# A change to a kernel

A Trainium2 kernel in raw Bass. Each change is traced through the code before it is run; then its result is given, and at the end why.

## The inputs

From the reference program:

~~~python
kernel_name = 'mk_vit_tower_d1_tok_img768_r4_e8acd8'
~~~

The reference program's inputs, by name, type and shape:

~~~text
x: float32 [64, 3, 224, 224]
L0_tok_freq_weight_h: float32 [16]
L0_tok_freq_weight_w: float32 [9]
L0_tok_proj_w: float32 [192, 432]
L0_tok_proj_b: float32 [192]
L0_tok_cls_token: float32 [1, 1, 192]
L0_tok_position_embeddings: float32 [1, 197, 192]
L0_attn_A_re: float32 [192, 64]
L0_attn_A_im: float32 [192, 64]
L0_attn_B_mat: float32 [192, 64]
L0_attn_C_mat: float32 [192, 64]
L0_attn_delta: float32 [192]
L0_ffn_router_w: float32 [192, 8]
L0_ffn_w_gate: float32 [8, 192, 192]
L0_ffn_w_up: float32 [8, 192, 192]
L0_ffn_w_down: float32 [8, 192, 192]
L0_ffn_ws_gate: float32 [192, 768]
L0_ffn_ws_up: float32 [192, 768]
L0_ffn_ws_down: float32 [768, 192]
L0_ffn_sg_w: float32 [192, 1]
L0_ffn_sg_b: float32 [1]
~~~

## The kernel

This version passes the check below. Parts that the changes do not touch are left out, as marked.

~~~python
from contextlib import ExitStack
import numpy as np
import concourse.bass as bass
from concourse import mybir
F32 = mybir.dt.float32
F16 = mybir.dt.float16
U32 = mybir.dt.uint32
ALU = mybir.AluOpType
ACT = mybir.ActivationFunctionType
B, C, IMG, P = 64, 3, 224, 16
SIDE = IMG // P
NPATCH = SIDE * SIDE
HALF = NPATCH // 2
SEQ = NPATCH + 1
D = 192
DH = D // 2
KH, KW = P, P // 2 + 1
NFREQ = KH * KW
FCH = NFREQ // 2
NST = 64
E, HE, HS = 8, 192, 768
EPS = 1e-5
SCALE = 16.0
GI = 4
NG = B // GI
GT = GI * NPATCH
ROWS = 128
NX = 18
NSLOT = 6
QG, RQ = 4, 32
KA, KB = 15, 14
KL = KA * KB
CG = 8
NCG = D // CG
TC = NPATCH
DQ = DH // 2
SKIP = KL - SEQ
RW = SKIP + 1 + HALF + TC
AREA = max(2 * NSLOT * GT, NPATCH * DQ)
NEARLY = AREA // (CG * TC)
NTOK = B * SEQ
BT, NT = 512, 4
LAST_NT = 3
NBLK = NTOK // BT + 1
LAST_START = NTOK - LAST_NT * 128
FIRST_IMAGES = 16
NSH = HS // 128
XW = 2 * D
RX = XW + 8
W_SHARED = 4 * HS + NSH * D
W_EXPERT = 4 * HE + 2 * D
W_COLS = W_SHARED + E * W_EXPERT
UNIT = BT
CAP = NTOK + UNIT
FILL = E * CAP
NFILL = 3
XROWS = FILL + NFILL * UNIT
OUT_ROWS = NTOK + UNIT
NTILE = (NBLK - 1) * NT + LAST_NT
HELD = NPATCH * DQ // D
NOWHERE = 1 << 22
NU = 60
MAX_UNITS = 2 * NTOK // UNIT + E
MIN_UNITS = -(-2 * NTOK // UNIT)
def pixel_fold():
    pairs, selfs = [], []
    for r in range(P):
        for s in range(P):
            q = ((-r) % P, (-s) % P)
            if q == (r, s):
                selfs.append((r, s))
            elif (r, s) < q:
                pairs.append(((r, s), q))
    first = [p for p, _ in pairs] + selfs[:2]
    second = [q for _, q in pairs] + selfs[:2]
    return first, second, len(pairs), selfs[2:]
def dft_constants():
    first, _, npairs, rest = pixel_fold()
    kh, kw = np.meshgrid(np.arange(KH), np.arange(KW), indexing="ij")
    kh, kw = kh.reshape(-1), kw.reshape(-1)
    def col(p):
        return np.cos(2 * np.pi * ((kh * p[0] + kw * p[1]) % P) / P) / P
    fa = np.stack([col(p) * (1.0 if n < npairs else 0.5) for n, p in enumerate(first)], 1)
    fx = np.zeros((NFREQ, C, ROWS))
    for c in range(C):
        for rep in range(3):
            for k, p in enumerate(rest):
                for j in range(QG):
                    fx[:, c, RQ * j + rep * 6 + c * 2 + k] = col(p)
    fa = fa.reshape(2, FCH, ROWS).transpose(1, 0, 2)
    fx = fx.reshape(2, FCH, C, ROWS).transpose(1, 0, 2, 3)
    return np.ascontiguousarray(fa, np.float32), np.ascontiguousarray(fx, np.float32)
def pixel_slots(area):
    at = [area[:, n * GT:(n + 1) * GT] for n in range(2 * NSLOT)]
    return at[0::2], at[1::2]
def load_pixels(sp, io, x_in, area, g, c):
    xa, xb = pixel_slots(area)
    n = C * g + c
    for dst, src in ((xa, "xa"), (xb, "xb")):
        sp.dma_start(dst[n % NSLOT], io[src][g, :, c]).then_inc(x_in[n % NSLOT], 16)
def pieces_of(region, shapes):
    views, at = [], 0
    for shape in shapes:
        size = int(np.prod(shape))
        flat = region[:, at:at + size]
        if len(shape) == 2:
            flat = flat.rearrange("p (a d) -> p a d", a=shape[0])
        elif len(shape) == 3:
            flat = flat.rearrange("p (k a d) -> p k a d", k=shape[0], a=shape[1])
        views.append(flat)
        at += size
    assert at <= region.shape[1]
    return views
def toeplitz_slots(area):
    size = CG * TC
    return [area[0:HALF + 1, i * size:(i + 1) * size].rearrange("p (q c t) -> p q c t", q=2, c=CG // 2)
            for i in range(NEARLY)]
def load_toeplitz(queue, taps, tile, n, landed):
    queue.dma_start(tile[0:HALF].rearrange("p q c t -> p (q c) t"),
                    bass.AP(taps.tensor, n * (CG * RW) + SKIP + 1, [(1, HALF), (RW, CG), (1, TC)])).then_inc(landed, 16)
    queue.dma_start(tile[HALF:HALF + 1].rearrange("p q c t -> p (q c) t"),
                    bass.AP(taps.tensor, n * (CG * RW) + SKIP, [(RW * D, 1), (RW, CG), (1, TC)])).then_inc(landed, 16)
def embed(nc, io, u, area, taps, resid, mixed, consts, early_in):
    with ExitStack() as ctx:
        def sb(name, shape, dt=F32):
            return ctx.enter_context(nc.sbuf_tensor(name, shape, dt))
        def sem(name):
            return ctx.enter_context(nc.semaphore(name))
        free = [u[:, k, b:b + B // 4].rearrange("p b d -> p (b d)") for k in range(2) for b in (B // 2, 3 * B // 4)]
        ssm, v, p, q, t1, t2, t4, t8, t14, ta, tb = pieces_of(
            free[0], ((5, DH), (2, DH), (2, DH), (4, DH)) + ((2, DH),) * 7)
        zqd, = pieces_of(free[1], ((2, DH, KB),))
        zq = zqd.rearrange("p k d b -> p k b d")[:, :, ::-1]
        sr, si = pieces_of(free[2], ((2, KA // 2, DH),) * 2)
        zpd, = pieces_of(free[3], ((2, DH, KA),))
        zp = zpd.rearrange("p k d a -> p k a d")[:, :, ::-1]
        fa, pw, pws, freq, fw = pieces_of(free[3], ((2, ROWS), (2, C, D), (2, C, D), (2, 2), (2,)))
        fx, = pieces_of(free[2], ((2, C, ROWS),))
        w_hi = sb("w_hi", [ROWS, C + 1, D], F16)
        w_lo = sb("w_lo", [ROWS, C, D], F16)
        w_x = sb("w_x", [ROWS, D], F16)
        signs = sb("signs", [ROWS, 2])
        kf = sb("kf", [CG * KA, NCG, CG * KB])
        zero = sb("zero", [DH, RW - KL])
        cl = sb("cl", [3, 2, D])
        hc = sb("hc", [3, D])
        cst = sb("cst", [3, 6])
        cmv = sb("cmv", [3, 2])
        cve = sb("cve", [3, 1])
        crs = sb("crs", [3, 1])
        uc = sb("uc", [3, D])
        k0 = sb("k0", [1, D])
        yc = sb("yc", [1, D])
        xa, xb = pixel_slots(area)
        xe = [sb(f"xe{i}", [ROWS, GT]) for i in range(2)]
        xh = [sb(f"xh{i}", [ROWS, C, GT], F16) for i in range(2)]
        xl = [sb(f"xl{i}", [ROWS, C, GT], F16) for i in range(2)]
        eh = [sb(f"eh{i}", [ROWS, GT], F16) for i in range(2)]
        es = [sb(f"es{i}", [ROWS, GT], F16) for i in range(2)]
        add = sb("add", [HALF, 2, D])
        pos = sb("pos", [HALF, 2, D])
        h = [sb(f"h{i}", [HALF, GI, 2, D]) for i in range(2)]
        st = sb("st", [HALF, GI * 2, 6])
        mv = [sb(f"mv{i}", [HALF, GI * 2, 2]) for i in range(2)]
        mhalf = sb("mhalf", [HALF, GI * 2, 1])
        eps = sb("eps", [HALF, GI * 2, 1])
        none = sb("none", [HALF, GI * 2, 1])
        ve = sb("ve", [HALF, GI * 2, 1])
        mr = sb("mr", [HALF, GI * 2, 1])
        rs = [sb(f"rs{i}", [HALF, GI * 2, 1]) for i in range(2)]
        nb = [sb(f"nb{i}", [HALF, GI * 2, 1]) for i in range(2)]
        ps = ctx.enter_context(nc.psum_tensor("ps", [128, 2 * GI, 512], F32))
        psw = ps[:, GI:GI + 2, 0:2 * D]
        psk = [ps[0:CG * KA, i * GI:(i + 1) * GI, 2 * D:2 * D + CG * KB] for i in range(2)]
        names = ("loaded_w", "loaded_a", "loaded_c", "pos_in", "pws_ready", "wps_ready", "whi_ready", "w_ready",
                 "hc_ready", "cmv_ready", "cve_ready", "crs_ready", "uc_ready", "vector_done", "powers_ready",
                 "kf_ready", "zero_ready", "taps_out", "k0_in", "yc_ready", "out_done",
                 "add_ready", "folded", "xh_ready", "xl_ready", "eh_ready", "es_ready", "tokens_ready",
                 "h_ready", "stats_ready", "mv_ready", "ve_ready", "rs_ready", "mr_ready", "nb_ready", "const_ready",
                 "u_ready", "h_out0", "h_out1")
        s = {name: sem(name) for name in names}
        x_in = [sem(f"x_in{i}") for i in range(NSLOT)]
        e_in = [sem(f"e_in{i}") for i in range(2)]
        KG, NK = 5, NCG // GI
        block = ctx.enter_context(nc.Block())
        @block.sync
        def _(sp):
            def load_rest(m):
                sp.dma_start(xe[m % 2][:], io["xe"][m]).then_inc(e_in[m % 2], 16)
            def taps_rows():
                for i in range(CG):
                    dst = bass.AP(taps.tensor, i * RW, [(KB, KA), (CG * RW, NCG), (1, KB)])
                    sp.dma_start(dst, kf[i * KA:(i + 1) * KA, :, i * KB:(i + 1) * KB]).then_inc(s["taps_out"], 16)
            def taps_first():
                with nc.allow_non_contiguous_dma(reason="one tap of each channel"):
                    for n in range(2):
                        for q in range(2):
                            rows = taps[n * DH:(n + 1) * DH, KL - 1].rearrange("(g q c) -> q g c", q=2, c=CG // 2)
                            dst = k0[:, n * DH + q * DQ:n * DH + (q + 1) * DQ]
                            sp.dma_start(dst.rearrange("p (g c) -> p g c", c=CG // 2),
                                         rows[q:q + 1]).then_inc(s["k0_in"], 16)
            for dst, src in ((freq, "freq"), (pw, "pw"), (fa, "fa"), (fx, "fx")):
                sp.dma_start(dst[0:FCH], io[src][:]).then_inc(s["loaded_w"], 16)
            for n in range(C):
                load_pixels(sp, io, x_in, area, 0, n)
            load_rest(0)
            for n in range(C, NSLOT):
                load_pixels(sp, io, x_in, area, n // C, n % C)
            load_rest(1)
            sp.wait_ge(s["zero_ready"], 1)
            for n in range(2):
                sp.dma_start(taps[n * DH:(n + 1) * DH, KL:RW], zero[:]).then_inc(s["taps_out"], 16)
            for g in range(NG):
                if g % QG == 0 and g >= 2 * QG:
                    sp.wait_ge(s["es_ready"], g // QG - 1)
                    load_rest(g // QG)
                for c in range(C):
                    n = C * g + c
                    if n >= NSLOT:
                        sp.wait_ge(s["xl_ready"], n - NSLOT + 1)
                        load_pixels(sp, io, x_in, area, g, c)
            sp.wait_ge(s["kf_ready"], NK)
            taps_rows()
            sp.wait_ge(s["uc_ready"], 1)
            sp.dma_start(u[HALF:HALF + 1, 0], uc[0:1].unsqueeze(1).to_broadcast([1, B, D])).then_inc(s["out_done"], 16)
            sp.dma_start(resid.rearrange("(b l) d -> l b d", l=SEQ)[0:1],
                         hc[0:1, :].unsqueeze(1).to_broadcast([1, B, D])).then_inc(s["out_done"], 16)
            sp.wait_ge(s["taps_out"], 16 * (2 + CG))
            taps_first()
            sp.wait_ge(s["xl_ready"], C * NG)
            for n, tile in enumerate(toeplitz_slots(area)):
                load_toeplitz(sp, taps, tile, n, early_in[n])
            sp.wait_ge(s["yc_ready"], 1)
            for c in range(4):
                sp.dma_start(mixed[c].rearrange("(b l) d -> l b d", l=SEQ)[0:1],
                             yc[0:1, c * DQ:(c + 1) * DQ].unsqueeze(1).to_broadcast([1, B, DQ])
                             ).then_inc(s["out_done"], 16)
            sp.wait_ge(s["out_done"], 16 * 6)
        @block.scalar
        def _(act):
            act.dma_start(ssm, io["ssm"][:]).then_inc(s["loaded_a"], 16)
            act.dma_start(cl[:], io["cls"][:]).then_inc(s["loaded_c"], 16)
            act.dma_start(signs[:], io["signs"][:]).then_inc(s["loaded_c"], 16)
            act.dma_start(add[:], io["pos"][0]).then_inc(s["pos_in"], 16)
            act.dma_start(pos[:], io["pos"][1]).then_inc(s["pos_in"], 16)
            def split(g):
                for c in range(C):
                    n = C * g + c
                    act.wait_ge(s["folded"], n + 1)
                    if g >= 2 and c == 0:
                        act.wait_ge(s["tokens_ready"], GI * (g - 1))
                    nc.scalar.copy(xh[g % 2][:, c], xa[n % NSLOT][:]).then_inc(s["xh_ready"], 1)
            def rest_high(m):
                act.wait_ge(e_in[m % 2], 16 * (m // 2 + 1))
                nc.scalar.copy(eh[m % 2][:], xe[m % 2][:]).then_inc(s["eh_ready"], 1)
            def store(g):
                act.wait_ge(s["h_ready"], GI * (g + 1))
                rows = resid.rearrange("(b l) d -> b l d", l=SEQ)[GI * g:GI * (g + 1), 1:SEQ]
                for k in range(2):
                    act.dma_start(rows[:, k * HALF:(k + 1) * HALF].rearrange("b l d -> l b d"),
                                  h[g % 2][:, :, k]).then_inc(s[f"h_out{g % 2}"], 16)
            def normal(g):
                act.wait_ge(s["nb_ready"], g + 1)
                if g == NG // 2:
                    act.wait_ge(s["powers_ready"], 1)
                if g == 3 * NG // 4:
                    act.wait_ge(s["tokens_ready"], GI * (KG + NK))
                for n in range(2 * GI):
                    last = nc.scalar.activation(u[0:HALF, n % 2, GI * g + n // 2], h[g % 2][:, n // 2, n % 2],
                                                ACT.Identity, bias=nb[g % 2][:, n], scale=rs[g % 2][:, n])
                last.then_inc(s["u_ready"], 1)
            def taps_out_of(r):
                act.wait_ge(s["h_ready"], GI * (KG + r + 1))
                nc.scalar.copy(kf[:, r * GI:(r + 1) * GI], psk[(KG + r) % 2]).then_inc(s["kf_ready"], 1)
            act.wait_ge(s["wps_ready"], 1)
            nc.scalar.copy(w_hi[:].rearrange("p (i c) e -> p i (c e)", i=2), psw).then_inc(s["whi_ready"], 1)
            for step in range(NG + 3):
                if step < NG and step % QG == 0:
                    rest_high(step // QG)
                if step < NG:
                    split(step)
                if 0 <= step - 2 < NG:
                    store(step - 2)
                if 0 <= step - 3 < NG:
                    normal(step - 3)
                if 0 <= step - 2 - KG < NK:
                    taps_out_of(step - 2 - KG)
                if step >= NG:
                    for name in (("w_r", "ident", "tri"), ("iota", "sgb"), ("ids", "ctab"))[step - NG]:
                        act.dma_start(consts[name][:], io[name][:]).then_inc(consts["in"], 16)
            for i in range(2):
                act.wait_ge(s[f"h_out{i}"], 16 * NG)
        @block.gpsimd
        def _(pool):
            def low(g):
                for c in range(C):
                    n = C * g + c
                    pool.wait_ge(s["xh_ready"], n + 1)
                    nc.gpsimd.tensor_tensor(xl[g % 2][:, c], xa[n % NSLOT][:], xh[g % 2][:, c],
                                            ALU.subtract).then_inc(s["xl_ready"], 1)
            def rstd(g):
                i = g % 2
                pool.wait_ge(s["mv_ready"], g + 1)
                if g >= 1:
                    pool.wait_ge(s["rs_ready"], g)
                nc.gpsimd.tensor_tensor(ve[:], mv[i][:, :, 1:2], eps[:], ALU.add).then_inc(s["ve_ready"], 1)
                pool.wait_ge(s["ve_ready"], g + 1)
                if g >= 2:
                    pool.wait_ge(s["u_ready"], g - 1)
                nc.gpsimd.tensor_tensor(rs[i][:], ve[:], mhalf[:], ALU.pow).then_inc(s["rs_ready"], 1)
                pool.wait_ge(s["rs_ready"], g + 1)
                if g >= 1:
                    pool.wait_ge(s["nb_ready"], g)
                nc.gpsimd.tensor_tensor(mr[:], mv[i][:, :, 0:1], rs[i][:], ALU.mult).then_inc(s["mr_ready"], 1)
                pool.wait_ge(s["mr_ready"], g + 1)
                nc.gpsimd.tensor_tensor(nb[i][:], none[:], mr[:], ALU.subtract).then_inc(s["nb_ready"], 1)
            nc.gpsimd.memset(zero[:], 0.0).then_inc(s["zero_ready"], 1)
            nc.gpsimd.memset(mhalf[:], -0.5).then_inc(s["const_ready"], 1)
            nc.gpsimd.memset(eps[:], EPS).then_inc(s["const_ready"], 1)
            nc.gpsimd.memset(none[:], 0.0).then_inc(s["const_ready"], 1)
            pool.wait_ge(s["const_ready"], 3)
            pool.wait_ge(s["cmv_ready"], 1)
            nc.gpsimd.tensor_scalar(cve[:], cmv[:, 1:2], EPS, None, ALU.add).then_inc(s["cve_ready"], 1)
            pool.wait_ge(s["cve_ready"], 1)
            nc.gpsimd.tensor_tensor(crs[:], cve[:], mhalf[0:3, 0], ALU.pow).then_inc(s["crs_ready"], 1)
            for step in range(NG + 3):
                if 0 <= step - 3 < NG:
                    rstd(step - 3)
                if step < NG:
                    low(step)
        @block.tensor
        def _(pe):
            pe.wait_ge(s["pws_ready"], 1)
            for c in range(C):
                for k in range(2):
                    nc.tensor.matmul(psw[:, c // 2, (c % 2) * D:(c % 2 + 1) * D], fa[0:FCH, k, :], pws[0:FCH, k, c, :],
                                     start=(k == 0), stop=(k == 1))
            for c in range(C):
                for k in range(2):
                    last = nc.tensor.matmul(psw[:, 1, D:2 * D], fx[0:FCH, k, c, :], pws[0:FCH, k, c, :],
                                            start=(c == 0 and k == 0), stop=(c == C - 1 and k == 1))
            last.then_inc(s["wps_ready"], 1)
            def tap_products(g, m):
                half, n = divmod((g - KG) * GI + m, NCG // 2)
                part = slice(half * NST, (half + 1) * NST)
                ch = slice(n * CG, (n + 1) * CG)
                for k in range(2):
                    last = nc.tensor.matmul(psk[g % 2][:, m], zpd[part, k, ch].rearrange("n d a -> n (d a)"),
                                            zqd[part, k, ch].rearrange("n d b -> n (d b)"),
                                            start=(k == 0), stop=(k == 1))
                return last
            for g in range(NG):
                i, j = g % 2, g % QG
                p = slice(RQ * j, RQ * j + NX)
                if g == 0:
                    pe.wait_ge(s["w_ready"], 1)
                pe.wait_ge(s["xl_ready"], C * g + C)
                pe.wait_ge(s["es_ready"], g // QG + 1)
                for m in range(GI):
                    bank = GI * i + m
                    if g >= 2:
                        pe.wait_ge(s["h_ready"], GI * (g - 2) + m + 1)
                    if m == 0 and KG <= g - 2 < KG + NK:
                        pe.wait_ge(s["kf_ready"], g - 1 - KG)
                    if m == 0 and g == KG:
                        pe.wait_ge(s["powers_ready"], 1)
                    for k in range(2):
                        out = ps[0:HALF, bank, k * D:(k + 1) * D]
                        t = slice((2 * m + k) * HALF, (2 * m + k + 1) * HALF)
                        for c in range(C):
                            nc.tensor.matmul(out, xh[i][:, c, t], w_hi[:, c], start=(c == 0), stop=False)
                            nc.tensor.matmul(out, xh[i][:, c, t], w_lo[:, c], start=False, stop=False)
                            nc.tensor.matmul(out, xl[i][:, c, t], w_hi[:, c], start=False, stop=False)
                        last = nc.tensor.matmul(out, es[g // QG % 2][p, t], w_x[p], start=False, stop=True)
                    if KG <= g < KG + NK:
                        last = tap_products(g, m)
                    last.then_inc(s["tokens_ready"], 1)
        @block.vector
        def _(dve):
# ... lines 380 to 384 left out
            def tt(o, a, b, op):
                step(nc.vector.tensor_tensor(o, a, b, op))
# ... lines 387 to 482 left out
                    dve.wait_ge(s["tokens_ready"], GI * g + m + 1)
                    nc.vector.scalar_tensor_tensor(
                        out=h[i][:, m].rearrange("p k d -> p (k d)"), in0=ps[0:HALF, GI * i + m, 0:2 * D],
                        scalar=1.0 / SCALE, in1=add[:].rearrange("p k d -> p (k d)"),
                        op0=ALU.mult, op1=ALU.add).then_inc(s["h_ready"], 1)
                dve.wait_ge(s["h_ready"], GI * (g + 1))
                if g >= 1:
                    dve.wait_ge(s["mv_ready"], g)
                for n in range(2 * GI):
                    last = nc.vector.bn_stats(st[:, n], h[i][:, n // 2, n % 2])
                last.then_inc(s["stats_ready"], 1)
                dve.wait_ge(s["stats_ready"], g + 1)
                if g >= 2:
                    dve.wait_ge(s["nb_ready"], g - 1)
                for n in range(2 * GI):
                    last = nc.vector.bn_aggr(mv[i][:, n], st[:, n])
                last.then_inc(s["mv_ready"], 1)
            dve.wait_ge(s["loaded_a"], 16)
            tt(v[:, 0], are, dl, ALU.mult)
            tt(v[:, 1], aim, dl, ALU.mult)
            step(nc.vector.tensor_scalar(v, v, 1.0 / 16, None, ALU.mult))
            order = 8
            step(nc.vector.tensor_scalar(p, v, 1.0 / order, None, ALU.mult))
            step(nc.vector.tensor_scalar(p[:, 0], p[:, 0], 1.0, None, ALU.add))
            dve.wait_ge(s["loaded_w"], 64)
            step(nc.vector.scalar_tensor_tensor(out=fw[0:FCH], in0=freq[0:FCH, 0], scalar=SCALE, in1=freq[0:FCH, 1],
                                                op0=ALU.mult, op1=ALU.mult))
            nc.vector.tensor_tensor(pws[0:FCH], pw[0:FCH],
                                    fw[0:FCH].unsqueeze(2).unsqueeze(3).to_broadcast([FCH, 2, C, D]),
                                    ALU.mult).then_inc(s["pws_ready"], 1)
            dve.wait_ge(s["loaded_c"], 32)
            nc.vector.tensor_tensor(hc[:], cl[:, 0], cl[:, 1], ALU.add).then_inc(s["hc_ready"], 1)
            dve.wait_ge(s["hc_ready"], 1)
            step(nc.vector.bn_stats(cst[:], hc[:]))
            nc.vector.bn_aggr(cmv[:], cst[:]).then_inc(s["cmv_ready"], 1)
            dve.wait_ge(s["pos_in"], 32)
            nc.vector.tensor_tensor(add[:], add[:], pos[:], ALU.add).then_inc(s["add_ready"], 1)
            for k in range(order - 1, 4, -1):
                taylor(k)
            dve.wait_ge(s["whi_ready"], 1)
            nc.vector.tensor_tensor(w_lo[:, 0:2].rearrange("p c e -> p (c e)"), psw[:, 0],
                                    w_hi[:, 0:2].rearrange("p c e -> p (c e)"), ALU.subtract)
            nc.vector.tensor_tensor(w_lo[:, 2], psw[:, 1, 0:D], w_hi[:, 2], ALU.subtract)
            nc.vector.scalar_tensor_tensor(out=w_x[:], in0=w_hi[:, C], scalar=signs[:, 0:1], in1=psw[:, 1, D:2 * D],
                                           op0=ALU.mult, op1=ALU.add).then_inc(s["w_ready"], 1)
            for k in range(4, 1, -1):
                taylor(k)
            dve.wait_ge(s["crs_ready"], 1)
            nc.vector.tensor_scalar(uc[:], hc[:], cmv[:, 0:1], crs[:], ALU.subtract, ALU.mult
                                    ).then_inc(s["uc_ready"], 1)
            dve.wait_ge(s["add_ready"], 1)
            for at in range(NG + 2):
                if at < NG:
                    fold(at)
                    if at % QG == 0:
                        low_rows(at // QG)
                if 0 <= at - 2:
                    finish(at - 2)
                chain(at)
            dve.wait_ge(s["k0_in"], 64)
            dve.wait_ge(s["uc_ready"], 1)
            nc.vector.scalar_tensor_tensor(out=yc[:], in0=k0[:], scalar=1.0 / SCALE, in1=uc[0:1, :],
                                           op0=ALU.mult, op1=ALU.mult).then_inc(s["yc_ready"], 1)
def store_mixed(queue, y, mixed, n, done, first, last):
    for q in range(2):
        rows = mixed[2 * n + q].rearrange("(b l) d -> b (l d)", l=SEQ)[first:last, DQ:SEQ * DQ]
        queue.dma_start(rows, y[q * B + first:q * B + last].rearrange("p l d -> p (l d)")).then_inc(done, 16)
def mix(nc, u, area, y_stored, taps, mixed, early_in):
    with ExitStack() as ctx:
        def sb(name, shape, dt=F32):
            return ctx.enter_context(nc.sbuf_tensor(name, shape, dt))
        def sem(name):
            return ctx.enter_context(nc.semaphore(name))
        CQ = CG // 2
        HG = NCG // 2
        NTAP = 4
        t = [sb(f"toeplitz{i}", [HALF + 1, 2, CQ, TC]) for i in range(NTAP)]
        early = toeplitz_slots(area)
        y = [sb("y", [128, NPATCH, DQ]), area[:, 0:NPATCH * DQ].rearrange("p (l d) -> p l d", l=NPATCH)]
        ps = ctx.enter_context(nc.psum_tensor("conv", [128, 4, 512], F32))
        t_in = [sem(f"t_in{i}") for i in range(NTAP)]
        conv0, conv1, y0, y1, y_out = (sem(n) for n in ("conv0", "conv1", "y0", "y1", "y_out"))
        block = ctx.enter_context(nc.Block())
        def channel(n, q, c):
            return n // HG * DH + q * DQ + n % HG * CQ + c
        @block.sync
        def _(sp):
            def load(n):
                if n < HG:
                    load_toeplitz(sp, taps, early[n % NEARLY], n, early_in[n % NEARLY])
                else:
                    load_toeplitz(sp, taps, t[n % NTAP], n, t_in[n % NTAP])
            for n in range(HG, HG + NTAP):
                load(n)
            for n in range(NEARLY, HG):
                sp.wait_ge(conv1, n - NEARLY + 1)
                load(n)
            for n in range(HG + NTAP, NCG):
                sp.wait_ge(conv1, n - NTAP + 1)
                load(n)
        @block.tensor
        def _(pe):
            for n in range(NCG):
                if n < HG:
                    tile = early[n % NEARLY]
                    pe.wait_ge(early_in[n % NEARLY], 32 * (n // NEARLY + 1))
                else:
                    tile = t[n % NTAP]
                    pe.wait_ge(t_in[n % NTAP], 32 * ((n - HG) // NTAP + 1))
                for bank, (done, used) in enumerate(((conv0, y0), (conv1, y1))):
                    if n >= 2:
                        pe.wait_ge(used, n - 1)
                    for c in range(2 * bank, 2 * bank + 2):
                        col = (c % 2) * TC
                        for q in range(2):
                            o = ps[q * B:(q + 1) * B, 2 * (n % 2) + bank, col:col + TC]
                            nc.tensor.matmul(o, u[0:HALF + 1, 0, :, channel(n, q, c)], tile[:, q, c, ::-1],
                                             start=True, stop=False)
                        for q in range(2):
                            o = ps[q * B:(q + 1) * B, 2 * (n % 2) + bank, col + HALF:col + TC]
                            last = nc.tensor.matmul(o, u[0:HALF, 1, :, channel(n, q, c)],
                                                    tile[0:HALF, q, c, ::-1][:, 0:HALF],
                                                    start=False, stop=True)
                    last.then_inc(done, 1)
        def out_view(n, bank):
            at = n % HG * CQ + 2 * bank
            return y[n // HG][:, :, at:at + 2].rearrange("p l c -> p c l")
        def sums(n, bank):
            return ps[:, 2 * (n % 2) + bank, 0:2 * TC].rearrange("p (c l) -> p c l", c=2)
        @block.scalar
        def _(act):
            for n in range(NCG):
                if n == HG:
                    act.wait_ge(y0, HG)
                    act.wait_ge(y1, HG)
                    store_mixed(act, y[0], mixed, 0, y_out, 0, B)
                act.wait_ge(conv0, n + 1)
                nc.scalar.mul(out_view(n, 0), sums(n, 0), 1.0 / SCALE).then_inc(y0, 1)
            act.wait_ge(y_out, 32)
            act.wait_ge(y0, NCG)
            act.wait_ge(y1, NCG)
            store_mixed(act, y[1], mixed, 1, y_stored, 0, FIRST_IMAGES)
        @block.vector
        def _(dve):
            for n in range(NCG):
                dve.wait_ge(conv1, n + 1)
                nc.vector.tensor_scalar(out_view(n, 1), sums(n, 1), 1.0 / SCALE, None, ALU.mult).then_inc(y1, 1)
def load_constants(nc, io, ctx):
    def sb(name, shape, dt=F32):
        return ctx.enter_context(nc.sbuf_tensor(name, shape, dt))
    k = {"w_r": sb("wrf", [128, 2, E + 1]),
         "ident": sb("ident", [128, 128], F16),
         "tri": sb("tri", [128, 128], F16),
         "iota": sb("iota", [128, NT, E]),
         "sgb": sb("sgb", [128, NT, E + 1]),
         "ids": sb("ids", [128, (NBLK + 1) * NT], U32),
         "ctab": sb("ctab", [128, table_fields()[1]]),
         "in": ctx.enter_context(nc.semaphore("const_in"))}
    return k
def feed_forward(nc, io, area, y_stored, resid, mixed, routed, parts, out, consts):
    with ExitStack() as ctx:
        t = {"w": [ctx.enter_context(nc.sbuf_tensor(f"ffn_w_{n}", [128, W_COLS], F16)) for n in ("hi", "lo")],
             "ident": consts["ident"],
             "units": ctx.enter_context(nc.sbuf_tensor("units", [128, 2, NU], U32)),
             "expert": ctx.enter_context(nc.sbuf_tensor("expert", [128, NU], F32)),
             "pairs": ctx.enter_context(nc.sbuf_tensor("pairs", [128, 1], U32)),
             "sums": (ctx.enter_context(nc.sbuf_tensor("sums", [128, NTILE - HELD, D], F32)),
                      area[:, 0:HELD * D].rearrange("p (t d) -> p t d", d=D))}
        shared_expert(nc, io, t, area, y_stored, resid, mixed, routed, out, consts)
        routed_experts(nc, t, routed, parts)
        combine(nc, t, parts, out)
# ... lines 654 to 668 left out
def shared_expert(nc, io, t, area, y_stored, resid, mixed, routed, out, consts):
    with ExitStack() as ctx:
        def sb(name, shape, dt=F32):
            return ctx.enter_context(nc.sbuf_tensor(name, shape, dt))
        def sem(name):
            return ctx.enter_context(nc.semaphore(name))
# ... lines 675 to 678 left out
        wr = [sb(f"wr_{n}", [128, 2, E + 1], F16) for n in ("hi", "lo")]
        wrf, tri, ids, ctab = (consts[n] for n in ("w_r", "tri", "ids", "ctab"))
        ones = sb("ones", [128, 128], F16)
        fields, _ = table_fields()
        def const(name, shape="p n -> p n", **kw):
            at, n = fields[name]
            return ctab[:, at:at + n].rearrange(shape, **kw)
        valid, far = (const(n, "p (k t) -> p k t", k=2) for n in ("valid", "far"))
        iota, sgb = consts["iota"], consts["sgb"]
        mhalf = sb("mhalf2", [128, NT, 1])
        eps = sb("eps2", [128, NT, 1])
# ... lines 690 to 692 left out
        LATER = {0: (4, 5, 6), NBLK - 2: (7, 8, 9), NBLK - 1: (10, 11)}
        def staged_at(b, m):
            late = LATER.get(b, ()) if isinstance(b, int) else ()
            return late[m // 2:m // 2 + 1] if m % 2 else ()
# ... lines 697 to 729 left out
        over = sb("over", [128, E, NBLK])
# ... lines 731 to 744 left out
        psg = ctx.enter_context(nc.psum_tensor("psg", [128, 2, 512], F32))
        psu = ctx.enter_context(nc.psum_tensor("psu", [128, 2, 512], F32))
        psx = ctx.enter_context(nc.psum_tensor("psx", [128, 2, 512], F32))
        pso = ctx.enter_context(nc.psum_tensor("pso", [128, 2, 512], F32))
# ... lines 749 to 757 left out
        ROUTE = 14
        SENT = 32 * NT
        SHIFT = LAST_START
        def schedule(eng, body):
            for b in range(NBLK):
                body(b, b % 2, tiles(b), tiles(b + 1))
        def tiles(b):
            return NT if b < NBLK - 1 else LAST_NT if b == NBLK - 1 else 0
# ... lines 766 to 768 left out
        def is_first(b):
            return isinstance(b, int) and b == 0
        @block.sync
        def _(sp):
            def load(b, q, nt):
                sp.dma_start(hin[q][:, 0:nt], rows(resid, b, nt)).then_inc(s[f"rows_in{q}"], 16)
                for c in range(4):
                    sp.dma_start(yin[q][:, 0:nt, c * DQ:(c + 1) * DQ],
                                 rows(mixed[c], b, nt)).then_inc(s[f"rows_in{q}"], 16)
            def stage_in(n):
                if n >= 2:
                    sp.wait_ge(s["stage_lo"], n - 1)
                at, width = pieces[n]
                sp.dma_start(stage[n % 2][:, 0:width], io["w_all"][:, at:at + width]).then_inc(s[f"stage_in{n % 2}"], 16)
            stage_in(0)
            stage_in(1)
            sp.wait_ge(y_stored, 32)
            load(0, 0, NT)
            stage_in(2)
            stage_in(3)
            load(1, 1, NT)
            y = area[:, 0:NPATCH * DQ].rearrange("p (l d) -> p l d", l=NPATCH)
            store_mixed(sp, y, mixed, 1, s["mixed_out"], FIRST_IMAGES, B)
            stage_in(4)
            stage_in(5)
            sp.wait_ge(s["mixed_out"], 32)
            sp.wait_ge(s["h2_ready"], 1)
            load(2, 0, NT)
            for n in (6, 7, 8):
                stage_in(n)
            for b in range(1, NBLK - 2):
                sp.wait_ge(s["h2_ready"], b + 1)
                load(b + 2, b % 2, tiles(b + 2))
            for n in (9, 10, 11):
                stage_in(n)
            sp.wait_ge(s["fill_ready"], 1)
            for n in range(NFILL):
                sp.dma_start(routed[FILL + n * UNIT:FILL + (n + 1) * UNIT].rearrange("(t p) d -> p t d", p=128),
                             fill[:]).then_inc(s["fillers"], 16)
            sp.dma_start(out[NTOK:OUT_ROWS].rearrange("(t p) d -> p t d", p=128),
                         fill[:, :, 0:XW // 2].bitcast(F32)).then_inc(s["fillers"], 16)
            sp.wait_ge(s["base_ready"], 1)
            for e in range(E):
                at = nc.sync.value_load(base_u[0:1, e:e + 1], min_val=e * CAP, max_val=e * CAP + NTOK)
                sp.dma_start(routed[bass.ds(at, UNIT)].rearrange("(t p) d -> p t d", p=128),
                             fill[:]).then_inc(s["fillers"], 16)
            sp.wait_ge(s["fillers"], 16 * (NFILL + 1 + E))
        def chunk_sem(b, m):
            return NSH * b + m
        @block.tensor
        def _(pe):
# ... lines 820 to 859 left out
            def down(b, nt, m):
# ... lines 861 to 871 left out
                last.then_inc(s["down"], 1)
            pe.wait_ge(consts["in"], 112)
            pe.wait_ge(s["wr_ready"], 1)
            pe.wait_ge(s["memsets"], 5)
# ... lines 876 to 898 left out
        def _(act):
            act.wait_ge(consts["in"], 112)
            nc.scalar.mul(wrf[:], wrf[:], SCALE).then_inc(s["wrf_hi"], 1)
            act.wait_ge(s["wrf_hi"], 1)
# ... lines 903 to 962 left out
        def _(pool):
            nc.gpsimd.memset(mhalf[:], -0.5).then_inc(s["memsets"], 1)
            nc.gpsimd.memset(eps[:], EPS).then_inc(s["memsets"], 1)
            nc.gpsimd.memset(ones[:], 1.0).then_inc(s["memsets"], 1)
            nc.gpsimd.memset(oh[:], 0.0).then_inc(s["memsets"], 1)
            nc.gpsimd.memset(fill[:].bitcast(F32), 0.0).then_inc(s["memsets"], 1)
            pool.wait_ge(s["memsets"], 5)
            def rstd(b, nt):
                pool.wait_ge(s["mv_ready"], b + 1)
                nc.gpsimd.tensor_tensor(ve[:, 0:nt], mv[:, 0:nt, 1:2], eps[:, 0:nt], ALU.add).then_inc(s["ve_ready"], 1)
                pool.wait_ge(s["ve_ready"], b + 1)
                nc.gpsimd.tensor_tensor(rs[:, 0:nt], ve[:, 0:nt], mhalf[:, 0:nt], ALU.pow).then_inc(s["rs_ready"], 1)
            def x_low(b, q, nt):
                pool.wait_ge(s["xhi_ready"], b + 1)
                nc.gpsimd.tensor_tensor(xs[q][:, 0:nt, D:D + 64], xn[:, 0:nt, 128:D], xs[q][:, 0:nt, 128:D], ALU.subtract)
                nc.gpsimd.tensor_tensor(xs[q][:, 0:nt, D + 64:XW], xn[:, 0:nt, 0:128], xs[q][:, 0:nt, 0:128],
                                        ALU.subtract).then_inc(s["xlo_ready"], 1)
            def send(b, q, t):
                if t == 0:
                    pool.wait_ge(s["slots_ready"], b + 1)
                    nc.gpsimd.tensor_tensor(carry[:], eps[:, 0], eps[:, 0], ALU.add)
                for k in range(2):
                    nc.gpsimd.indirect_dma_start(
                        out=routed[:, :], out_offset=bass.IndirectOffsetOnAxis(ap=slot[q][:, k, t:t + 1], axis=0),
                        in_=rows_w[q][:, t, :], in_offset=None, bounds_check=XROWS - 1,
                        oob_is_err=False).then_inc(s[f"sent{q}"], 16)
            rstd(0, NT)
            x_low(0, 0, NT)
            def body(b, q, nt, nn):
                for m in range(NSH):
                    if nn and m == 0:
                        rstd(b + 1, nn)
                    if nn and m == 2:
                        x_low(b + 1, 1 - q, nn)
                    if m == 0:
                        send(b, q, 0)
                    elif 2 <= m <= nt:
                        send(b, q, m - 1)
            schedule(pool, body)
            pool.wait_ge(s["sent1"], SENT // 2 * (NBLK - 1))
            pool.wait_ge(s["sent0"], SENT // 2 * (NBLK - 1) + 32 * LAST_NT)
        @block.vector
        def _(dve):
            dve.wait_ge(s["memsets"], 5)
            dve.wait_ge(consts["in"], 112)
            dve.wait_ge(s["wrf_hi"], 2)
            nc.vector.tensor_tensor(wr[1][:], wrf[:], wr[0][:], ALU.subtract).then_inc(s["wr_ready"], 1)
# ... lines 1010 to 1090 left out
            def unit_table():
# ... lines 1092 to 1096 left out
                X = mybir.AxisListType.X
# ... lines 1098 to 1192 left out
def routed_experts(nc, t, routed, parts):
    with ExitStack() as ctx:
        def sb(name, shape, dt=F32):
            return ctx.enter_context(nc.sbuf_tensor("unit_" + name, shape, dt))
# ... lines 1197 to 1217 left out
        psg = ctx.enter_context(nc.psum_tensor("u_gate", [128, 512], F32))
        psu = ctx.enter_context(nc.psum_tensor("u_up", [128, 512], F32))
        psc = ctx.enter_context(nc.psum_tensor("u_short", [128, 512], F32))
        psx = ctx.enter_context(nc.psum_tensor("u_turn", [128, 2, 512], F32))
        pso = ctx.enter_context(nc.psum_tensor("u_out", [128, 2, 512], F32))
# ... lines 1223 to 1226 left out
        s = {name: ctx.enter_context(nc.semaphore("r_" + name)) for name in names}
# ... lines 1228 to 1244 left out
        def _(sp):
            n = pairs(nc.sync)
            def load(i, q):
                wait(sp, "xt_ps", 2 * (i - 1))
                wait(sp, "words_ready", i - 1)
                at = table(nc.sync, 0, i)
                sp.dma_start(xu[q][:], routed[bass.ds(at, UNIT)].rearrange("(t p) d -> p t d", p=128)
                             ).then_inc(s[f"x_in{q}"], 16)
            schedule(n, sp, load)
            load(2 * n, 0)
# ... lines 1255 to 1307 left out
        def _(act):
            n = pairs(nc.scalar)
            S = slice(128 - H1, 128)
            def x_out(i, q):
                act.wait_ge(s["xt_ps"], 2 * i + 2)
                nc.scalar.copy(xt[q][:, 2], px16[1][:, 0:UNIT]).then_inc(s["xt_a"], 1)
            def y_out(i, q):
                act.wait_ge(s["down"], i + 1)
                wait(act, f"sent{q}", 32 * (i - q))
                act.wait_ge(s["meta"], i + 1)
                for k in range(2, NT):
                    last = nc.scalar.mul(y[q][:, k], pso[:, 1, (k - 2) * D:(k - 1) * D], gates[q][:, k:k + 1])
                last.then_inc(s["y_a"], 1)
            x_out(0, 0)
            def body(i, q):
                act.wait_ge(s["g_ps"], i + 1)
                wait(act, "h0_ready", i)
                nc.scalar.activation(sg0[:], psg[:], ACT.Silu, scale=1.0 / SCALE).then_inc(s["sg0_ready"], 1)
                act.wait_ge(s["c_ps"], i + 1)
                wait(act, "h1_ready", i)
                nc.scalar.activation(sg1[S], psc[0:H1], ACT.Silu, scale=1.0 / SCALE).then_inc(s["sg1_ready"], 1)
                act.wait_ge(s["h0_ready"], i + 1)
                wait(act, "down", i - 1)
                nc.scalar.copy(h0h[q][:], h0[q][:]).then_inc(s["h0h_ready"], 1)
                x_out(i + 1, 1 - q)
                act.wait_ge(s["h1_ready"], i + 1)
                nc.scalar.copy(h1s[q][S], h1[q][S]).then_inc(s["h1h_ready"], 1)
                if not (isinstance(i, int) and i == 0):
                    y_out(i - 1, 1 - q)
            schedule(n, act, body)
            y_out(2 * n - 1, 1)
        @block.gpsimd
        def _(pool):
            n = pairs(nc.gpsimd)
            def send(i, q):
                pool.wait_ge(s["meta"], i + 1)
                pool.wait_ge(s["y_a"], i + 1)
                pool.wait_ge(s["y_d"], i + 1)
                wait(pool, "turn", i)
                nc.gpsimd.tensor_tensor(carry[:], const[:], const[:], ALU.add).then_inc(s["turn"], 1)
                for k in range(NT):
                    nc.gpsimd.indirect_dma_start(
                        out=parts[:, :], out_offset=bass.IndirectOffsetOnAxis(ap=token[q][:, k:k + 1], axis=0),
                        in_=y[q][:, k, :], in_offset=None, bounds_check=2 * NTOK - 1,
                        oob_is_err=False).then_inc(s[f"sent{q}"], 16)
            nc.gpsimd.memset(const[:], 0.0).then_inc(s["const_ready"], 1)
            nc.gpsimd.memset(span[:], float(NTOK)).then_inc(s["const_ready"], 1)
            pool.wait_ge(s["const_ready"], 2)
            def body(i, q):
                if not (isinstance(i, int) and i == 0):
                    send(i - 1, 1 - q)
            schedule(n, pool, body)
            send(2 * n - 1, 1)
            for q in range(2):
                pool.wait_ge(s[f"sent{q}"], 64 * n)
        @block.vector
        def _(dve):
            n = pairs(nc.vector)
            S = slice(128 - H1, 128)
# ... lines 1367 to 1417 left out
                if not (isinstance(i, int) and i == 0):
                    meta(i - 1, 1 - q)
                    y_out(i - 1, 1 - q)
            schedule(n, dve, body)
            meta(2 * n - 1, 1)
            y_out(2 * n - 1, 1)
def combine(nc, t, parts, out):
    with ExitStack() as ctx:
        RING = 6
        y = [ctx.enter_context(nc.sbuf_tensor(f"part{i}", [128, 2, NT, D], F32)) for i in range(RING)]
        y_in = [ctx.enter_context(nc.semaphore(f"c_y_in{i}")) for i in range(RING)]
        one_added, both_added, stored = (ctx.enter_context(nc.semaphore("c_" + n))
                                         for n in ("one_added", "both_added", "stored"))
        block = ctx.enter_context(nc.Block())
        def tiles(b):
            return NT if b < NBLK - 1 else LAST_NT
        def start(b):
            return b * BT if b < NBLK - 1 else LAST_START
        @block.sync
        def _(sp):
            for b in range(NBLK):
                i, nt = b % RING, tiles(b)
                if b >= RING:
                    sp.wait_ge(both_added, b - RING + 1)
                for k in range(2):
                    at = k * NTOK + start(b)
                    sp.dma_start(y[i][:, k, 0:nt], parts[at:at + nt * 128].rearrange("(t p) d -> p t d", p=128)
                                 ).then_inc(y_in[i], 16)
        @block.vector
        def _(dve):
            for b in range(NBLK):
                i, nt = b % RING, tiles(b)
                dve.wait_ge(y_in[i], 32 * (b // RING + 1))
                runs = sums_runs(t, b, nt)
                for lo, hi, sums in runs:
                    last = nc.vector.tensor_tensor(sums, sums, y[i][:, 0, lo:hi], ALU.add)
                last.then_inc(one_added, 1)
                dve.wait_ge(one_added, b + 1)
                for lo, hi, sums in runs:
                    last = nc.vector.tensor_tensor(sums, sums, y[i][:, 1, lo:hi], ALU.add)
                last.then_inc(both_added, 1)
        @block.scalar
        def _(act):
            n = 0
            for b in range(NBLK):
                nt = tiles(b)
                act.wait_ge(both_added, b + 1)
                for lo, hi, sums in sums_runs(t, b, nt):
                    old = (NBLK - 1) * BT - LAST_START if b == NBLK - 1 else 0
                    if old:
                        act.dma_start(out[LAST_START + old:LAST_START + 128], sums[old:128, 0]).then_inc(stored, 16)
                        lo, sums = lo + 1, sums[:, 1:]
                        n += 1
                    rows = out[start(b) + lo * 128:start(b) + hi * 128].rearrange("(t p) d -> p t d", p=128)
                    act.dma_start(rows, sums).then_inc(stored, 16)
                    n += 1
            act.wait_ge(stored, 16 * n)
def build(nc, io, out):
    taps = nc.dram_tensor("taps", (D, RW), F32, kind="Internal").ap()
    resid = nc.dram_tensor("resid", (NTOK, D), F32, kind="Internal").ap()
    mixed = nc.dram_tensor("mixed", (4, NTOK, DQ), F32, kind="Internal").ap()
    routed = nc.dram_tensor("routed", (XROWS, RX // 2), U32, kind="Internal").ap()
    parts = nc.dram_tensor("parts", (2 * NTOK, D), F32, kind="Internal").ap()
    with ExitStack() as outer:
        y_stored = outer.enter_context(nc.semaphore("y_stored"))
        area = outer.enter_context(nc.sbuf_tensor("area", [128, AREA], F32))
        consts = load_constants(nc, io, outer)
        early_in = [outer.enter_context(nc.semaphore(f"early_in{i}")) for i in range(NEARLY)]
        with ExitStack() as ctx:
            u = ctx.enter_context(nc.sbuf_tensor("u", [128, 2, B, D], F32))
            embed(nc, io, u, area, taps, resid, mixed, consts, early_in)
            mix(nc, u, area, y_stored, taps, mixed, early_in)
        feed_forward(nc, io, area, y_stored, resid, mixed, routed, parts, out, consts)
def constants():
    fa, fx = dft_constants()
    signs = np.zeros((ROWS, 2), np.float32)
    for j in range(QG):
        signs[RQ * j + 6:RQ * j + 12, 0] = -1.0
        signs[RQ * j + 12:RQ * j + 18, 1] = -1.0
    iota = np.broadcast_to(np.arange(E, dtype=np.float32), (128, NT, E))
    slot = np.arange(NT)[None] * 128 + np.arange(128)[:, None]
    ids = [b * BT + slot for b in range(NBLK - 1)] + [LAST_START + slot, NOWHERE + 0 * slot]
    return {"fa": fa, "fx": fx, "signs": signs, "iota": np.ascontiguousarray(iota),
            "ids": np.concatenate(ids, 1).astype(np.uint32), "ctab": table_constants(),
            "ident": np.eye(128, dtype=np.float16), "tri": np.triu(np.ones((128, 128)), 1).astype(np.float16)}
def table_fields():
    widths = (("valid", 2 * NT), ("far", 2 * NT), ("cap", E), ("starts", E + 1), ("thr", NBLK), ("unit", NU),
              ("below", (E + 1) * E), ("even", NU // 2))
    fields, at = {}, 0
    for name, width in widths:
        fields[name] = (at, width)
        at += width
    return fields, at
def table_constants():
    fields, total = table_fields()
    t = np.zeros((128, total), np.float32)
    old = NBLK * BT - BT - LAST_START
    valid = np.ones((128, 2, NT), np.float32)
    valid[:old, 1, 0] = 0.0
    far = (1.0 - valid) * XROWS
    valid[:, 1, LAST_NT:] = 0.0
    values = {"valid": valid.reshape(128, -1), "far": far.reshape(128, -1), "cap": np.arange(E) * CAP,
              "starts": np.r_[0, np.full(E, CAP)], "thr": np.arange(NBLK) * UNIT, "unit": np.arange(NU),
              "below": np.tril(np.ones((E + 1, E)), -1).reshape(-1), "even": 2 * np.arange(NU // 2)}
    for name, (at, width) in fields.items():
        t[:, at:at + width] = values[name]
    return t
def layout(inputs):
    g = {k.replace("L0_", ""): np.asarray(v) for k, v in inputs.items()}
    first, second, _, rest = pixel_fold()
    x = g["x"].reshape(B, C, SIDE, P, SIDE, P).transpose(1, 3, 5, 0, 2, 4).reshape(C, P * P, NG, GT)
    def pick(pix):
        return x[:, [r * P + s for r, s in pix]]
    a = {"xa": pick(first).transpose(2, 1, 0, 3), "xb": pick(second).transpose(2, 1, 0, 3)}
    rest = pick(rest).transpose(2, 0, 1, 3).reshape(NG, 2 * C, GT)
    a["xe"] = np.zeros((NG // QG, QG, RQ, GT), np.float32)
    a["xe"][:, :, 0:NX] = np.tile(rest, (1, 3, 1)).reshape(NG // QG, QG, NX, GT)
    a["xe"] = a["xe"].reshape(NG // QG, ROWS, GT)
    a["pw"] = g["tok_proj_w"].T.reshape(C, 2, FCH, D).transpose(2, 1, 0, 3)
    wh = np.repeat(g["tok_freq_weight_h"], KW).reshape(2, FCH)
    ww = np.tile(g["tok_freq_weight_w"], KH).reshape(2, FCH)
    a["freq"] = np.stack([wh, ww]).transpose(2, 0, 1)
    pos = g["tok_position_embeddings"][0]
    bias = np.broadcast_to(g["tok_proj_b"], (HALF, 2, D))
    a["pos"] = np.stack([bias, pos[1:].reshape(2, HALF, D).transpose(1, 0, 2)])
    a["cls"] = np.broadcast_to(np.stack([g["tok_cls_token"][0, 0], pos[0]]), (3, 2, D))
    def states(m):
        m = m.reshape(2, 2, NCG // 2, CG // 2, NST).transpose(0, 4, 2, 1, 3)
        return m.reshape(128, DH)
    delta = np.broadcast_to(g["attn_delta"][:, None], (D, NST))
    a["ssm"] = np.stack([states(m) for m in (g["attn_A_re"], g["attn_A_im"], g["attn_B_mat"], g["attn_C_mat"], delta)], 1)
    cols = []
    def add_columns(m):
        cols.extend([m[0:128], np.concatenate([m[128:D], m[128:D]], 0)])
    add_columns(np.concatenate([g["ffn_ws_gate"], g["ffn_ws_up"]], 1))
    cols.append(g["ffn_ws_down"].reshape(NSH, 128, D).transpose(1, 0, 2).reshape(128, NSH * D))
    for e in range(E):
        wg, wu = g["ffn_w_gate"][e], g["ffn_w_up"][e]
        add_columns(np.concatenate([wg[:, 0:128], wu[:, 0:128], wg[:, 128:HE], wu[:, 128:HE]], 1))
# ... lines 1557 to 1565 left out
def kernel(**inputs):
# ... lines 1567 to 1569 left out
    nc = _bacc.Bacc("TRN2", target_bir_lowering=False, num_devices=1)
    arrays, io = {}, {}
    for name, a in layout(inputs).items():
        arrays[f"in_{name}_dram"] = a
        io[name] = nc.dram_tensor(f"in_{name}_dram", a.shape, _mybir.dt.from_np(a.dtype), kind="ExternalInput").ap()
    out = nc.dram_tensor("out_0_dram", (OUT_ROWS, D), _mybir.dt.float32, kind="ExternalOutput").ap()
    build(nc, io, out)
    r = _run(nc, [arrays], core_ids=[0])
    return r.results[0]["out_0_dram"][:NTOK].reshape(B, SEQ, D)
~~~

## The check

Each version is built for the chip and then run in the instruction-level simulator with its race detector on. The run must end, and the outputs must be finite and agree with the reference within bounds. A version can fail by a data race, a semaphore race, a deadlock, NaN or inf, wrong values, a read of memory that it has not written, or a refusal by the build. The simulator fills memory that was never written with NaN and refuses most reads of bytes that still belong to an earlier tile.

## Change 1, to the kernel above

~~~diff
--- before.py
+++ after.py
@@ -120,7 +120,7 @@
                     bass.AP(taps.tensor, n * (CG * RW) + SKIP + 1, [(1, HALF), (RW, CG), (1, TC)])).then_inc(landed, 16)
     queue.dma_start(tile[HALF:HALF + 1].rearrange("p q c t -> p (q c) t"),
                     bass.AP(taps.tensor, n * (CG * RW) + SKIP, [(RW * D, 1), (RW, CG), (1, TC)])).then_inc(landed, 16)
-def embed(nc, io, u, area, taps, resid, mixed, consts, early_in):
+def embed(nc, io, u, area, taps, resid, mixed, consts, early_in, row_out):
     with ExitStack() as ctx:
         def sb(name, shape, dt=F32):
             return ctx.enter_context(nc.sbuf_tensor(name, shape, dt))
@@ -234,8 +234,8 @@
             for c in range(4):
                 sp.dma_start(mixed[c].rearrange("(b l) d -> l b d", l=SEQ)[0:1],
                              yc[0:1, c * DQ:(c + 1) * DQ].unsqueeze(1).to_broadcast([1, B, DQ])
-                             ).then_inc(s["out_done"], 16)
-            sp.wait_ge(s["out_done"], 16 * 6)
+                             ).then_inc(row_out, 16)
+            sp.wait_ge(s["out_done"], 16 * 2)
         @block.scalar
         def _(act):
             act.dma_start(ssm, io["ssm"][:]).then_inc(s["loaded_a"], 16)
@@ -547,7 +547,7 @@
     for q in range(2):
         rows = mixed[2 * n + q].rearrange("(b l) d -> b (l d)", l=SEQ)[first:last, DQ:SEQ * DQ]
         queue.dma_start(rows, y[q * B + first:q * B + last].rearrange("p l d -> p (l d)")).then_inc(done, 16)
-def mix(nc, u, area, y_stored, taps, mixed, early_in):
+def mix(nc, u, area, y_stored, taps, mixed, early_in, row_out):
     with ExitStack() as ctx:
         def sb(name, shape, dt=F32):
             return ctx.enter_context(nc.sbuf_tensor(name, shape, dt))
@@ -580,6 +580,7 @@
             for n in range(HG + NTAP, NCG):
                 sp.wait_ge(conv1, n - NTAP + 1)
                 load(n)
+            sp.wait_ge(row_out, 16 * 4)
         @block.tensor
         def _(pe):
             for n in range(NCG):
@@ -1482,11 +1483,12 @@
         y_stored = outer.enter_context(nc.semaphore("y_stored"))
         area = outer.enter_context(nc.sbuf_tensor("area", [128, AREA], F32))
         consts = load_constants(nc, io, outer)
+        row_out = outer.enter_context(nc.semaphore("row_out"))
         early_in = [outer.enter_context(nc.semaphore(f"early_in{i}")) for i in range(NEARLY)]
         with ExitStack() as ctx:
             u = ctx.enter_context(nc.sbuf_tensor("u", [128, 2, B, D], F32))
-            embed(nc, io, u, area, taps, resid, mixed, consts, early_in)
-            mix(nc, u, area, y_stored, taps, mixed, early_in)
+            embed(nc, io, u, area, taps, resid, mixed, consts, early_in, row_out)
+            mix(nc, u, area, y_stored, taps, mixed, early_in, row_out)
         feed_forward(nc, io, area, y_stored, resid, mixed, routed, parts, out, consts)
 def constants():
     fa, fx = dft_constants()
~~~

### Trace

1. The diff by hunk.
 - `embed` gains a parameter `row_out`.
 - In `embed`'s sync stream, the four `mixed[c]` row DMAs, sourced from `yc[0:1, ...]`, now increment `row_out` instead of `s["out_done"]`. The closing wait drops from `16 * 6` to `16 * 2`.
 - `mix` gains the same parameter.
 - `mix`'s sync stream ends with `sp.wait_ge(row_out, 16 * 4)`.
 - `build` creates semaphore `row_out` in `outer` and passes it to both calls.

2. Does the count on `out_done` still agree? Its remaining increments are the `u[HALF:HALF + 1, 0]` broadcast and the `resid` class row, 16 each, so 32. The wait is 16 * 2 = 32, met only when both have fully landed. `hc` and `uc` are therefore finished as sources, and the bias row of `u` has landed, before `embed` ends. This count closes.

3. Does the count on `row_out` agree? Four DMAs, c = 0..3, add 16 each, making 64. The wait in `mix` is 64 and nothing else increments this semaphore. It lives in `outer`, so it is not released between the blocks. No other wait uses an intermediate value, so mixed completions cannot satisfy anything early. No hang and no semaphore race follows here.

4. Is the destination in DRAM protected? The row DMAs write `mixed[c]` at l = 0 of each image. In `mix`, `store_mixed` writes columns `DQ:SEQ * DQ` of each image's flattened row, which are l = 1..196. These bytes are disjoint. The first readers of l = 0 are the `yin` loads in `shared_expert`, and sync issues them after its own wait for 64 at the end of `mix`. That side closes by `sp.wait_ge(row_out, 16 * 4)`.

5. Is the source protected? `yc = sb("yc", [1, D])` is entered into `embed`'s own `ExitStack`. On return from `embed` its SBUF bytes are released. The old wait for 96 held sync until all four reads of `yc` were over. Now sync passes with only the first two DMAs counted, so up to four reads of `yc` may be outstanding when `mix` begins. What goes into those bytes next?

6. Addresses, measured from the end of `u`, since `free[...]` pieces and `area` views allocate nothing. In order, in bytes per partition:
 - `w_hi` 4 * 192 * 2 = 1536, `w_lo` 1152, `w_x` 384: running 3072.
 - `signs` 8: 3080.
 - `kf` 24 * 112 * 4 = 10752: 13832.
 - `zero`: SKIP = 210 - 197 = 13, RW = 13 + 1 + 98 + 196 = 308, so (308 - 210) * 4 = 392: 14224.
 - `cl` 1536: 15760; `hc` 768: 16528.
 - `cst` 24, `cmv` 8, `cve` 4, `crs` 4: 16568.
 - `uc` 768: 17336; `k0` 768: 18104.
 - `yc` 768: bytes 18104 to 18872, partition 0.
 Rounding small tensors up to 32 bytes would move `yc` to about 18240 to 19008.

7. `mix` allocates first `t = [sb(f"toeplitz{i}", [HALF + 1, 2, CQ, TC]) ...]`, each 2 * 4 * 196 * 4 = 6272 bytes on partitions 0..98. With the released space reused from the same base, t[0] is 0..6272, t[1] 6272..12544, t[2] 12544..18816, t[3] 18816..25088. `yc` falls inside t[2], with its tail in t[3]; under rounding it still spans t[2] and t[3]. Partition 0 belongs to both.

8. When are t[2] and t[3] written? HG = 12, NTAP = 4. `mix`'s sync stream opens with `for n in range(HG, HG + NTAP): load(n)`, that is n = 12, 13, 14, 15 into t[0], t[1], t[2], t[3]. There is no wait at all before these. n = 14 writes t[2][0:98], including partition 0, and n = 15 writes t[3][0:98]. The new `row_out` wait stands after every load, following n = 23, so it does not precede them.

9. Could queue order stand in for the wait? Both sides are issued by sync. The Trainium skill, on its DMA page, says that one issued copy spreads over up to 16 engines which finish independently, and that nothing orders DMAs across engines. Within one queue of one engine, a later descriptor's completion does imply that an earlier one has finished reading. That would protect a read-before-overwrite only if the same engine handled both.
 The row DMA has destination and source [1, 64, 48], whose slowest non-unit dimension is 64, giving k = 16. The Toeplitz body has 98 partitions on both sides, giving k = 14. Partition 0 is written by one engine while the row's 64 repeats, each a read of the same `yc` bytes, are spread over 16. Fifteen engines' reads are unordered with that write.

10. Could another wait on the path order them? Compute engines in `mix` do not wait on `row_out`, and the block change is a meeting of instruction streams: whether it adds anything for outstanding DMAs is not shown. The kernel itself ends its blocks with explicit DMA waits, such as `act.wait_ge(s[f"h_out{i}"], 16 * NG)`. The semaphore that signals the `yc` reads is waited on only after the loads. So the write to t[2] and the read of `yc` are unordered.

11. The suspicion in the other direction: does `dve` write `yc` safely before the row DMAs? `sp.wait_ge(s["yc_ready"], 1)` precedes them, and `yc_ready` follows the vector instruction. That closes. Nor does the added semaphore strain the 256: `embed` adds 39 + 6 + 2 = 47, and NEARLY = 9408 // 1568 = 6 in `outer`. SBUF space is unchanged by the diff.

12. Weighing: the counts, the DRAM rows and the semaphore lifetime all hold. The one open access is the source `yc`, whose bytes pass to `toeplitz2` and `toeplitz3`, which are overwritten by unguarded loads right after the four row DMAs are issued. Whether the data come out wrong depends on timing, but the lack of order is present on every schedule. A detector should report an SBUF race between the `yc` read and the Toeplitz load before any output is compared. The remaining doubt is that a same-queue read followed by a write may be treated as ordered. Forecast: a data race.

Verdict before the run: it fails with a data race (chance of passing: 10 in 100).

### Result

The version failed with a data race.

~~~text
RaceCondition: Single-core race (core 0)
WRITE(toeplitz2) without proper synchronization with prior op READ(yc) that updates row_out to 16, but this WRITE only waited on row_out >= 0. Both are SDMA packets (numbered per (queue, engine) ring, over the whole run, in the order their producers registered them): prior is packets on HWDGE queue of SP (qSPDynamicHW) engines 0,1,2,3,4,5,6,7,8,9,10,11,12,13,14,15 (#132 on engine 0); current is packets on HWDGE queue of SP (qSPDynamicHW) engines 0,1,2,3,4,5,6,7,8,9,10,11,12,13 (#140 on engine 0): the two DMAs spray these bytes over their engines differently (or the simulator does not know whic [cut]
Prior Instruction I-234 :  SP DMACopy wait:S[yc_ready]>=1 out=[dt.float32@mixed_set:[[9456, 64], [1, 1], [1, 48]]] in=[dt.float32@yc_set:[[192, 1], [0, 64], [1, 48]]] queue=qSPDynamicHW mode=Copy oob_is_err=True cce_op=AluOpType.bypass single_packet=False ant_dge_precooked=False  update:S[row_out]+=16
Current Instruction I-3204 :  SP DMACopy out=[dt.float32@toeplitz2_set:[[1568, 98], [196, 8], [1, 196]]] in=[dt.float32@taps_set+34510:[[1, 98], [308, 8], [1, 196]]] queue=qSPDynamicHW mode=Copy oob_is_err=True cce_op=AluOpType.bypass single_packet=False ant_dge_precooked=True  update:S[t_in2]+=16
~~~

## Trying a fix

Steps 5 to 10 found it: I-234 reads `yc`, released with `embed`; I-3204, the body load for n = 14, writes `toeplitz2` there, 16 engines against 14, row_out unwaited. `yc` must outlive the wait for 64; a place beside `u` gives that without moving the wait.

~~~diff
--- before.py
+++ after.py
@@ -121,5 +121,5 @@
     queue.dma_start(tile[HALF:HALF + 1].rearrange("p q c t -> p (q c) t"),
                     bass.AP(taps.tensor, n * (CG * RW) + SKIP, [(RW * D, 1), (RW, CG), (1, TC)])).then_inc(landed, 16)
-def embed(nc, io, u, area, taps, resid, mixed, consts, early_in, row_out):
+def embed(nc, io, u, yc, area, taps, resid, mixed, consts, early_in, row_out):
     with ExitStack() as ctx:
         def sb(name, shape, dt=F32):
@@ -151,5 +151,4 @@
         uc = sb("uc", [3, D])
         k0 = sb("k0", [1, D])
-        yc = sb("yc", [1, D])
         xa, xb = pixel_slots(area)
         xe = [sb(f"xe{i}", [ROWS, GT]) for i in range(2)]
@@ -1488,5 +1487,6 @@
         with ExitStack() as ctx:
             u = ctx.enter_context(nc.sbuf_tensor("u", [128, 2, B, D], F32))
-            embed(nc, io, u, area, taps, resid, mixed, consts, early_in, row_out)
+            yc = ctx.enter_context(nc.sbuf_tensor("yc", [1, D], F32))
+            embed(nc, io, u, yc, area, taps, resid, mixed, consts, early_in, row_out)
             mix(nc, u, area, y_stored, taps, mixed, early_in, row_out)
         feed_forward(nc, io, area, y_stored, resid, mixed, routed, parts, out, consts)
~~~

`yc` now lies beside `u` until `mix` has returned, after its wait for 64, so no Toeplitz tile shares its bytes. The total in `embed` stays the same; `mix` gains 768 bytes, for about 201,600 of roughly 212,992 per partition; `feed_forward` gains none. The class rows in `mixed` are disjoint from those of `store_mixed`. The remaining risk is a hidden overlap in DRAM, which looks small. Chance of passing: 93 in 100.

The patched version passed the check.

The run confirms that a longer-lived `yc` removes the race, and it showed no second fault; the patched version was not run on a chip. The patch cures the fault and adds no order: the wait for 64 stays at the end of `mix`. It gives up 768 bytes per partition in `mix`. Waiting for `row_out` before the first loads of `mix` would also close it, but the row DMAs could then no longer be in flight beside those loads.

## Why change 1 failed

The rule is on the Trainium skill's DMA page: sharing a queue does not order two DMAs across the engines, so bytes that a DMA still reads may pass to a later DMA's write only once something, such as the completion wait, shows that the read has finished, unless each such write follows the read in one ring, that is one queue of one engine. Before the change, `16 * 6` on `out_done` held `embed` open until those reads were over. By that page a chip could also store Toeplitz data in `mixed`; not run.

The trace in hindsight. The forecast was right, by the true cause: steps 5 to 9 decided it. Recounted: 18104, 18872, 6272, 12544, 18816, k = 16 and 14, and the 47 and 6 of step 11 all hold.

One slip: step 2 calls the broadcast "the bias row of `u`", but its source is `uc`, the normalised class token.

The result settles step 12's doubt: the checker does not take the shared queue as order here. It also settles step 10's: nothing in the block change supplied the missing wait. The spill into `toeplitz3` in step 7 was not reported and remains likely in the failing version.

No deciding step rested on a left-out line; step 10 only left the block's effect open.

To carry over. When a DMA's completion wait is moved past the end of an allocation scope, check the lifetime of the DMA's SBUF source as well as its destination: find which later tensor takes those bytes and whether its first write comes after the moved wait.
